# A change to a kernel

A Trainium2 kernel in raw Bass. Each change is traced through the code before it is run; then its result is given, and at the end why.

## The inputs

From the reference program:

~~~python
kernel_name = 'mk_cond_resid_d1_seqx_r2_324d77'
_drawn_inputs = setup_inputs
def setup_inputs(seed: int=0):
    np.random.seed(seed)
    _w = jnp.asarray
    def _rec_inputs():
        import jax
        import jax.numpy as jnp
        _rk = jax.random.key(seed)
        x = 7.22e-05 + 1 * jax.random.normal(jax.random.fold_in(_rk, 1), (16, 512, 1024), jnp.float32)
        _lenS = 512 - jax.random.randint(jax.random.fold_in(_rk, 7), (16,), 0, max(1, 512 // 4) + 1, jnp.int32)
        _lenS2 = 512 - jax.random.randint(jax.random.fold_in(_rk, 8), (16,), 0, max(1, 512 // 4) + 1, jnp.int32)
        cond_2048 = jax.random.bernoulli(jax.random.fold_in(_rk, 11), 0.5063, (16, 1024)).astype(jnp.float32)
        return (x, cond_2048)
    x, cond_2048 = _rec_inputs()
    def _L0_cond_setup():
        import jax, jax.numpy as jnp
        import numpy as np
        NH = 8
        NEG = -1e+30
        key = jax.random.key(seed)
        k1, k2, k3, k4 = jax.random.split(key, 4)
        B, D, T = (4, 512, 1024)
        x = jax.random.normal(k1, (B, D, T), dtype=jnp.float32)
        mask = jax.random.randint(k2, (B, T), 0, 2).astype(jnp.float32)
        lim = float(np.sqrt(6.0 / (D + D)))
        Wq = jax.random.uniform(k3, (D, D), dtype=jnp.float32, minval=-lim, maxval=lim)
        Wo = jax.random.uniform(k4, (D, D), dtype=jnp.float32, minval=-lim, maxval=lim)
        return {'x': x, 'mask': mask, 'Wq': Wq, 'Wo': Wo}
    _L0_cond_all = _L0_cond_setup()
    _L0_cond_in = {k: v for k, v in _L0_cond_all.items() if k in ('Wq', 'Wo')}
    del _L0_cond_all
    return {'x': x, 'cond_2048': cond_2048, 'L0_cond_Wq': _L0_cond_in['Wq'], 'L0_cond_Wo': _L0_cond_in['Wo']}
def setup_inputs(seed=0):
    import zlib
    import numpy as np
    out = dict(_drawn_inputs(seed))
    spreads = {}
    factors = {}
    for name, (base, spread) in spreads.items():
        noise = np.random.default_rng([zlib.crc32(name.encode()), seed]).standard_normal(out[name].shape)
        drawn = base * np.exp(spread * noise) if base else spread * noise
        out[name] = jnp.asarray(drawn.astype(out[name].dtype))
    for name, factor in factors.items():
        out[name] = (out[name] * factor).astype(out[name].dtype)
    return out
~~~

## The kernel

This version passes the check below. Parts that the changes do not touch are left out, as marked.

~~~python
from contextlib import ExitStack
import concourse.bass as bass
from concourse import mybir
P = 128
F32 = mybir.dt.float32
F32R = mybir.dt.float32r
BF16 = mybir.dt.bfloat16
F16 = mybir.dt.float16
I32 = mybir.dt.int32
ALU = mybir.AluOpType
ACT = mybir.ActivationFunctionType
AX = mybir.AxisListType
HEADS = 8
DK = 64
PAIRS = HEADS // 2
NEG = -1e30
SLOTS = 4
OPA, OPB, OPY, OPX = range(4)
PAIR_STEPS = [
    ((0, 0), (0, 1), "proj", (2, 1)), ((0, 3), (0, 4), "proj", (3, 0)), ((1, 0), (1, 1), "proj", (3, 1)),
    ((1, 3), (1, 4), "out", 0), ((2, 0), (2, 1), "out", 1), ((2, 3), (2, 4), "out", 2), ((3, 0), (3, 1), "out", 3),
    ((3, 3), (3, 4), "out", 4),
    ((4, 3), (4, 3), "proj", (4, 0)), ((4, 4), (4, 4), "proj", (4, 1)), ((5, 3), (5, 4), "proj", (5, 0)),
    ((6, 0), (6, 1), "proj", (5, 1)), ((7, 0), (7, 1), "proj", (6, 0)), ((7, 3), (7, 4), "w", 0)]
V_STEPS = {1: ((0, 2, 1), (0, 3, 0)), 2: ((4, 0, 0), (4, 0, 1)), 3: ((5, 0, 0), (5, 1, 0)), 4: ((6, 3, 0), (6, 4, 0))}
XT_STEPS = [(1, 2, 1), (2, 2, 1), (3, 2, 1), (4, 1, 0), (4, 2, 1)]
XBAR_STEP = (6, 2, 1)
LAST_W_AT = ((6, 4), (7, 0))
LAST_W_PART_AT = [(7, 1, 1), (7, 2, 0), (7, 4, 0), (7, 4, 0), (7, 4, 1)]
MT_AT = 1
CTX_HIGH_AT = {(0, 4): 3, (4, 1): 0, (4, 4): 1, (6, 4): 2}
CTX_LOW_AT = {(1, 1, 0): 3, (4, 4, 0): 0, (5, 1, 0): 1, (7, 1, 0): 2}
RECIPROCAL_AT = [(2, 1), (2, 1), (2, 1), (2, 1)]
SCALE_AT = [(3, 0), (3, 1)]
MASKED_AT = [(0, 0), (0, 1)]
WO_HIGH_AT = [(0, 3), (0, 4), (1, 0), (1, 1)]
WO_LOW_AT = [(1, 3), (1, 4), (2, 0), (2, 1)]
ADD_W_AT = [(0, 0), (0, 1), (0, 3), (0, 4), (1, 0)]
SCATTER_TAIL_AT = [(1, 1), (1, 3), (1, 4), (2, 0), (2, 1)]
GATHER_TAIL_AT = [(2, 3), (2, 4), (3, 0), (3, 1), (3, 3)]
SCATTER_AT = [(3, 4), (4, 0), (4, 1), (5, 0), (5, 1)]
TAIL_SUM_AT = [(4, 3), (4, 4), (5, 2), (5, 3), (5, 4)]
GATHER_AT = [(6, 0), (6, 1), (6, 3), (6, 4), (7, 0)]
SUM_AT = [(7, 1), (7, 2), (7, 3), (7, 4)]
FIRST_SUM_AT = [(0, 0), (0, 1), (0, 3), (0, 4)]
HOT_ROW_AT = [(0, 0), (0, 3), (1, 0), (1, 2), (1, 3), (1, 4), (2, 0), (2, 2), (2, 3), (2, 4), (3, 0), (3, 2), (3, 3), (3, 4)]
ORDER_AT = [(0, 1), (0, 4), (1, 1), (1, 3), (1, 4), (2, 0), (2, 1), (2, 3), (2, 4), (3, 0), (3, 1), (3, 3), (3, 4), (4, 0)]
FULL_PROJ_AT = [(0, 3), (1, 3), (2, 3), (4, 2), (4, 3), (5, 3), (6, 3), (7, 3)]
FULL_PROJ = [(2, 1), (3, 0), (3, 1), (4, 0), (4, 1), (5, 0), (5, 1), (6, 0)]
# ... lines 50 to 82 stand in the diff
IN_PLACE_POOL = {
    (0, 0): [("add_w", -1, 0), ("add_w", -1, 1)], (0, 2): [("scatter", -1, 5)], (0, 4): [("add_w", -1, 2), ("scatter", -1, 6)],
    (1, 0): [("add_w", -1, 3), ("scatter", -1, 7)], (1, 2): [("add_w", -1, 4)], (1, 4): [("scatter", -1, 8), ("scatter", -1, 9)],
    (2, 0): [("gather", 0, 5), ("gather", 0, 6), ("scatter", -1, 0)], (2, 4): [("gather", 0, 7), ("gather", 0, 8)],
    (3, 0): [("gather", 0, 9), ("sum_tokens", 0, 5)], (3, 2): [("scatter", -1, 1)], (3, 4): [("scatter", -1, 2), ("sum_tokens", 0, 6)],
    (4, 0): [("sum_tokens", 0, 7), ("gather", 2, 0)], (4, 2): [("scatter", -1, 3)], (4, 4): [("sum_tokens", 0, 8), ("gather", 2, 1)],
    (5, 0): [("sum_tokens", 0, 9)], (5, 2): [("scatter", -1, 4)], (5, 4): [("gather", 2, 2)],
    (6, 0): [("gather", 2, 3)], (6, 2): [("gather", 2, 4)], (6, 4): [("sum_tokens", 1, 1)],
    (7, 0): [("sum_tokens", 1, 2)], (7, 2): [("sum_tokens", 1, 3)], (7, 4): [("sum_tokens", 1, 4)]}
class Form:
    def __init__(self, name, NT, R, T, NP, NA, split, steps=()):
        self.name, self.NT, self.R, self.T = name, NT, R, T
        self.C = NT * R
        self.H = self.C // 2
        self.NTALL = -(-T // R)
        self.RL = T - R * (self.NTALL - 1)
        self.NTAIL = self.NTALL - NT
        self.NB = 3 if split else 2
        self.NP, self.NA = NP, NA
        self.split = split
        self.keeps_q = split and self.C <= 540
        self.steps = steps
        self.in_place = bool(steps)
        self.SU = len(steps) if steps else 2 * NT
        pieces = [piece for _, group in steps for piece in group]
        self.spare_red = sum(len(steps[j][1]) for j in REDUCE_ORDER[:REDUCE_ORDER.index(SPARE) + 1]) if steps else 0
        self.max_ends = [max((i + 1 for i, piece in enumerate(piece for j in REDUCE_ORDER for piece in steps[j][1]) if piece[0] == k),
                             default=0) for k in range(NT)] if steps else []
        self.EU = len(pieces) if steps else 2 * NT
        self.step_ends = [sum(len(group) for _, group in steps[:j + 1]) for j in range(len(steps))]
        self.tile_ends = [max((i + 1 for i, piece in enumerate(pieces) if piece[0] == k), default=2 * k + 2) for k in range(NT)]
        self.values_at = {2: [(1, k) for k in range(NT)]} if split else \
            {k: [(0, k - 1) if k else (1, NT - 1)] for k in range(NT)}
    def rows(self, k):
        return self.RL if k == self.NTALL - 1 else self.R
def in_place_jobs(has_prev, has_next):
    table = {(h, slot): [] for h in range(HEADS) for slot in range(1, 9)}
    for h, jobs in IN_PLACE_JOBS.items():
        for slot, name, arg, chunks in jobs:
            if name == "out" and not has_prev or name == "xT" and not has_next or not has_prev and (name, arg) in (("proj", (1, 1)), ("V", (0, 0)), ("V", (0, 1))):
                continue
            if name in ("proj", "V") and arg[0] >= PAIRS and not has_next:
                continue
            if has_prev or chunks is None or len(chunks) == 4:
                table[h, slot].append((0, name, arg, chunks))
            elif chunks[-1] == 3:
# ... lines 129 to 135 stand in the diff
        if h > 0 or has_prev:
            table[h, 4].insert(0, (0, "L", h - 1, None))
    if not has_prev:
        for i, at in enumerate(IN_PLACE_ORDER_AT):
            table[at].append((0, "order", 2 + i, None))
    return table
def misc_jobs(form, has_prev, has_next):
    NT = form.NT
    if form.in_place:
        return in_place_jobs(has_prev, has_next)
    table = {(h, k): [] for h in range(HEADS) for k in range(NT)}
    def whole(part, name, arg, at):
        table[at].append((part, name, arg, None))
    def in_chunks(name, arg, first, last):
        if first == last:
            table[first] += [(0, name, arg, (0, 1)), (1, name, arg, (2, 3))]
        else:
            table[first] += [(0, name, arg, (0,)), (1, name, arg, (1,))]
            table[last] += [(0, name, arg, (2,)), (1, name, arg, (3,))]
    if form.split:
        for h in range(HEADS):
            if h > 0 or has_prev:
                whole(1, "L", h - 1, (h, 2))
        for pair, places in V_STEPS.items():
            if pair < PAIRS or has_next:
                for i, (h, k, part) in enumerate(places):
                    whole(part, "V", (pair, i), (h, k))
        for first, last, name, arg in PAIR_STEPS:
            if (has_prev if name == "out" else name == "w" or arg[0] < PAIRS or has_next):
                in_chunks(name, arg, *(LAST_W_AT if name == "w" and not has_next else (first, last)))
        if has_next:
            for k, (h, at, part) in enumerate(XT_STEPS):
                whole(part, "xT", k, (h, at))
        whole(XBAR_STEP[2], "xbar", 0, XBAR_STEP[:2])
        if not has_prev:
            for i, at in enumerate(ORDER_AT):
                whole(0, "order", 2 + i, at)
        for h in range(HEADS):
            if h < HEADS - 1 or has_next:
                whole(1, "mT", h + 1, (h, MT_AT))
        for jobs in table.values():
            jobs.sort(key=lambda entry: entry[0])
        return table
    for h in range(HEADS):
        if h % 2 == 1 and (h < 7 or has_next):
            whole(0, "V", ((h + 1) // 2, 0), (h, 0))
            whole(0, "V", ((h + 1) // 2, 1), (h, 1))
# ... lines 183 to 187 left out
    for at, pair in zip(FULL_PROJ_AT, FULL_PROJ):
        if at < (4, 0) or has_next:
            in_chunks("proj", pair, at, at)
    if has_next:
        for k in range(NT):
            whole(1, "xT", k, (3, k))
    whole(0, "xbar", 0, (7, 1))
# ... lines 195 to 197 left out
    for jobs in table.values():
        jobs.sort(key=lambda entry: entry[0])
    return table
def pool_jobs(form, has_prev, has_next, has_third):
    NT, NTAIL = form.NT, form.NTAIL
    table = {(h, k): [] for h in range(HEADS) for k in range(NT)}
# ... lines 204 to 239 left out
    scatters = [steps[steps.index(at) + 2] for at in FULL_OUT_AT]
    gathers = [max(steps[steps.index(at) + 2], (1, 4)) for at in scatters]
# ... lines 242 to 253 left out
    table = {(h, k, a): [] for h in range(HEADS) for k in range(form.NT) for a in range(2)}
# ... lines 255 to 268 left out
def front_jobs(form):
    if form.in_place:
        return ([("xT", k, -1) for k in range(form.NT)] + [("proj", (0, 0), 0), ("proj", (0, 1), 0)]
                + [("V", (0, 0), 0), ("V", (0, 1), 0), ("proj", (1, 0), 0), ("order", 1, 0), ("proj", (1, 1), 0)]
                + [("first", 0, 0)] + [("mT", (0, part), 0) for part in range(len(ROW_PARTS))])
    return ([("xT", k, -1) for k in range(form.NT)] + [("proj", (0, 0), 0), ("proj", (0, 1), 0)]
            + [("V", (0, 0), 0), ("V", (0, 1), 0), ("proj", (1, 0), 0)]
            + ([("order", 1, 0)] if form.split else []) + [("proj", (1, 1), 0)]
            + [("proj", (2, 0), 0), ("mT", 0, 0)])
def tail_jobs(form):
    return [("L", -1, 0)] + ([] if form.split else [("out", k, 0) for k in range(form.NT)])
def with_banks(form, batches):
    def bankless(name):
        return form.split and not form.in_place and name == "mT"
    def give(ended, busy, soon):
        order = [k for k, job in ended if k not in busy]
        jobs = dict(ended)
        bank = order[-1] if soon and jobs[order[0]] and jobs[order[0]][0] == "L" else order[0]
        return bank, jobs[bank]
    def end(bank, job, ended):
        return [entry for entry in ended if entry[0] != bank] + [(bank, job)]
# ... lines 290 to 323 left out
        table, ended = give_table(misc_jobs(form, b > 0, b < batches - 1), ended if b == 0 else one_later(ended))
# ... lines 325 to 334 left out
def attention_kernel(nc, x_rows, mask_t, wq, wqT, woT, out_rows, B, T, D):
# ... lines 336 to 340 left out
    with ExitStack() as ctx:
# ... lines 342 to 349 left out
        S = ST + MX
# ... lines 351 to 369 left out
        proj_ready, v_ready, mT_ready = sem("proj_ready"), sem("v_ready"), sem("mT_ready")
# ... lines 371 to 376 left out
        mx_red, mcol_done, mrow_done, lo_done = sem("mx_red"), sem("mcol_done"), sem("mrow_done"), sem("lo_done")
# ... lines 378 to 401 left out
        for f, t in zip(forms, tensors):
# ... lines 403 to 439 left out
            keep("V", [P, 2, f.NT, P], F32)
# ... lines 441 to 499 left out
        def _(sp):
# ... lines 501 to 503 left out
            def body(f, t, plan):
                NT, R = f.NT, f.R
                def copy_operands(s, h):
                    slot, r0, stage = h % SLOTS, DK * (h % 2), (h // 2) % 2
# ... lines 508 to 511 left out
                    for op, half, src in ((OPA, 0, hi), (OPA, 1, lo), (OPB, 0, hi), (OPB, 1, hi), (OPY, 0, hi),
                                          (OPX, 0, lo)):
                        sp.dma_start(t["ops"][DK * half:DK * half + DK, slot, op, :].bitcast(F32),
                                     src.bitcast(F32)).then_inc(
                                       put_max_ops[slot] if op in (OPA, OPB) else put_score_ops[slot], 16)
                def put_max_row(s, h):
                    wait_alone(sp, mrow_done, s + 1, sp_passed)
# ... lines 519 to 653 left out
        def _(act):
            act.wait_ge(consts_made, 8)
            def body(f, t, plan):
# ... lines 657 to 681 left out
                def job(name, arg, bank, b, par):
                    if name == "xT":
# ... lines 684 to 689 left out
                    elif name == "xbar":
# ... lines 691 to 698 left out
                    elif name == "proj":
# ... lines 700 to 703 left out
                        for slot in ((2 * g) % SLOTS, (2 * g + 1) % SLOTS):
                            at_least(act, put_max_ops[slot], 64 * (2 * b + g // 2))
                            at_least(act, put_score_ops[slot], 32 * (2 * b + g // 2))
# ... lines 707 to 711 left out
                    elif name == "V":
# ... lines 713 to 717 left out
                        nc.scalar.copy(t["V"][:R, g % 2, 4 * part:4 * part + n, :],
# ... lines 719 to 729 left out
                def row_part(h, part, s, bank):
# ... lines 731 to 733 left out
                    nc.scalar.copy(t["ops"][DK:DK + 1, h % SLOTS, OPX, R * first:R * past],
                                   MB[bank][0:1, 0:R * (past - first)]).then_inc(mrow_done, 1)
                def max_row(h, b, s, bank):
# ... lines 737 to 739 left out
                    nc.scalar.copy(t["mrow"][:, h % 2, :], row).then_inc(mrow_done, 1)
# ... lines 741 to 759 left out
                    nc.scalar.add_instruction(mybir.InstLoadActFuncSet(
                        name=nc.get_next_instruction_name(), act_func_set_id=EXP_AND_LN))
                for k in range(f.NA):
                    zero_masked(0, k)
                if f.split:
                    keep_G(0, MX[0])
                for name, arg, bank, before in plan[0]:
                    if name == "mT" and f.in_place:
                        row_part(0, arg[1], 0, bank)
                    elif name == "mT":
                        max_row(0, 0, 0, bank)
                    elif name not in ("order", "first"):
                        job(name, arg, bank, 0 if name in ("proj", "V") else -1, 1)
                    if f.split and (name, arg) == ("xT", NT - 1):
                        keep_G(1, MX[1])
                    if f.in_place and (name, arg) == ("V", (0, 0)):
                        keep_G(2, ST[1])
                    if f.in_place and (name, arg) == ("proj", (1, 0)):
                        keep_G(3, ST[2])
                if f.split and not f.in_place:
                    keep_G(2, ST[0])
                    keep_G(3, ST[1])
                if f.split:
                    act.wait_ge(idx_made, 2)
                def exponentials(s, h, b, j, scores):
                    pieces = f.steps[j][1]
                    act.wait_ge(s_ready, f.SU * s + SCORE_ORDER.index(j) + 1)
                    for i, (k, q0, q1, c0) in enumerate(pieces):
                        n = NT * s + k
                        at_least(act, pv_done, n - f.NP + 1)
                        old = n - f.NP
                        at_least(act, pacc_step, (NT - 1) * (old // NT) + max(old % NT, 1))
                        nc.scalar.activation(t["Pt"][:R, n % f.NP, q0:q1],
                                             scores[:R, c0:c0 + q1 - q0], ACT.Exp,
                                             bias=t["kbias"][:R, b, k:k + 1], scale=SCALE).then_inc(exp_done, 1)
                def batch_in_place(b, par, table, has_prev, has_next):
                    def finish(h, slot):
                        for part, name, arg, chunks, bank, before, ends in table[h, slot]:
                            if not ends:
                                continue
                            if name == "L":
                                keep_sums(HEADS * b + arg, bank)
                            elif name == "mT":
                                row_part(arg[0], arg[1], HEADS * b + arg[0], bank)
                            elif name not in ("order", "first", "second"):
                                job(name, arg, bank, b, par)
                    for h in range(HEADS):
# ... lines 807 to 813 stand in the diff
                            if j == 3 and has_next and 2 <= h < 2 + f.NA:
                                zero_masked(b + 1, h - 2)
                            if not has_prev and h in (0, 1) and j in (1, 4):
                                wo_high(2 * h + (j == 4))
                            if j == 1 and h in IN_PLACE_CTX_HIGH_AT:
                                pair = IN_PLACE_CTX_HIGH_AT[h]
                                if pair < PAIRS - 1:
                                    ctx_high(b, pair)
                                elif has_prev:
                                    ctx_high(b - 1, pair)
                        for slot in (6, 7, 8):
                            finish(h, slot)
                def batch(b, par, table, has_prev, has_next):
                    if f.in_place:
                        batch_in_place(b, par, table, has_prev, has_next)
                        return
                    for h in range(HEADS):
                        s = HEADS * b + h
                        for k in range(NT):
                            if k == 1 and not f.split and (h > 0 or has_prev):
                                keep_ctx(s - 1, h - 1)
                            n = NT * s + k
                            at_least(act, pv_done, n - f.NP + 1)
                            ko, so = k - f.NP, s
                            while ko < 0:
                                ko, so = ko + NT, so - 1
                            at_least(act, pacc_step, (NT - 1) * so + max(ko, 1))
                            for half in range(2):
                                act.wait_ge(s_ready, 2 * n + half + 1)
                                nc.scalar.activation(t["Pt"][:R, (NT * s + k) % f.NP, half * H:half * H + H],
                                                     ST[(2 * (NT * h + k) + half) % 3][:R, 0:H], ACT.Exp,
                                                     bias=t["kbias"][:R, b, k:k + 1],
                                                     scale=SCALE).then_inc(exp_done, 1)
                            for part, name, arg, chunks, bank, before, ends in table[h, k]:
                                if not ends:
                                    continue
                                if name == "L":
                                    keep_sums(s - 1, bank)
                                elif name == "mT":
                                    max_row(arg, b, s + 1, bank)
                                elif name != "order":
                                    job(name, arg, bank, b, par)
                            if f.split and not has_prev and (h, k) in WO_HIGH_AT:
                                wo_high(WO_HIGH_AT.index((h, k)))
                            if f.split and (h, k) in CTX_HIGH_AT:
                                pair = CTX_HIGH_AT[h, k]
                                if pair < PAIRS - 1:
# ... lines 861 to 863 left out
                            if has_next and (h, k) in masked_at(f):
                                zero_masked(b + 1, masked_at(f).index((h, k)))
# ... lines 866 to 874 left out
        def _(dve):
# ... lines 876 to 898 left out
            def body(f, t, plan):
# ... lines 900 to 974 left out
                def reduce_step(s, h, j, scores):
                    turn = REDUCE_ORDER.index(j)
                    dve.wait_ge(mx_ready, f.SU * s + turn + 1)
                    for k, q0, q1, c0 in f.steps[j][1]:
                        seen = sum(piece[0] == k for i in REDUCE_ORDER[:turn] for piece in f.steps[i][1])
# ... lines 980 to 989 left out
                def job(name, arg, bank, b, par, s):
                    if name == "proj":
# ... lines 992 to 997 left out
                    elif name == "order":
# ... lines 999 to 1001 left out
                    elif name == "xT" and f.split:
# ... lines 1003 to 1092 left out
                    nc.vector.tensor_tensor(t["idx"][:R, 1:],
                                            ST[2][:R, NTALL:B * NTALL].rearrange("p (b i) -> p b i", b=B - 1),
                                            t["boff"][:R, 1:], ALU.add).then_inc(idx_made, 1)
                if f.in_place:
                    nc.vector.memset(t["mxp"][:, :, NT - 1, 2:3], -3e38).then_inc(pad_set, 1)
                for name, arg, bank, before in plan[0]:
                    if name == "mT" and f.in_place:
                        if arg[1] == 0:
                            for j in REDUCE_ORDER[3:]:
                                reduce_step(0, 0, j, S[f.steps[j][0]])
                        column_part(0, 0, arg[1])
                    elif name == "mT":
                        for m in range(2 * NT):
                            reduce_max(0, 0, m)
                    elif name == "first":
                        for j in REDUCE_ORDER[:2]:
                            reduce_step(0, 0, j, S[f.steps[j][0]])
                        reduce_step(0, 0, SPARE, MB[bank])
                    job(name, arg, bank, -1 if name == "xT" else 0, 1 if name == "xT" else 0, 0)
                    if f.split and (name, arg) == ("xT", NT - 1):
                        move_tables()
                    if f.split and (name, arg) == ("proj", (0, 0)):
                        hot_tiles(t["late_hot_tile"])
                    if f.split and (name, arg) == ("proj", (0, 1)):
                        hot_row_of(1)
                if not f.in_place:
                    for m in range(2 * NT):
                        reduce_max(1, 1, m)
                def batch_in_place(b, par, table, has_prev, has_next):
                    def finish(h, slot, names):
                        for part, name, arg, chunks, bank, before, ends in table[h, slot]:
                            if ends and name in names:
                                job(name, arg, bank, b, par, 0)
                    for h in range(HEADS):
                        s = HEADS * b + h
                        ahead = h < HEADS - 1 or has_next
                        for j, step in enumerate(REDUCE_ORDER):
                            slot = SCORE_ORDER.index(step) + 1
                            if step != SPARE:
                                finish(h, slot, ("out",))
                            if ahead:
                                if step == SPARE:
                                    bank = next(entry[4] for entry in table[h, 3] if entry[1] == "first")
                                reduce_step(s + 1, h + 1, step, MB[bank] if step == SPARE else S[f.steps[step][0]])
                                if step in COLUMN_AFTER:
                                    column_part(s + 1, h + 1, COLUMN_AFTER[step])
                            if step != SPARE:
# ... lines 1140 to 1156 stand in the diff
                            alone("w_part", k, b, par, 0)
                def batch(b, par, table, has_prev, has_next):
                    if f.in_place:
                        batch_in_place(b, par, table, has_prev, has_next)
                        return
                    extras = vector_jobs(f, has_prev, has_next)
                    late = []
                    for h in range(HEADS):
                        s = HEADS * b + h
                        for k in range(NT):
                            for a in range(2):
                                if h < HEADS - 2 or has_next:
                                    reduce_max(s + 2, h + 2, 2 * k + a)
                                done = [j for j in table[h, k] if j[1] in ("proj", "out", "xT", "order") and j[6]]
                                due = [j for j in done if j[0] == 0] if a == 1 else late
                                for part, name, arg, chunks, bank, before, ends in due:
                                    job(name, arg, bank, b, par, s - 1)
                                if a == 1:
                                    late = [j for j in done if j[0] == 1]
                                for name, arg in extras[h, k, a]:
                                    alone(name, arg, b, par, h - 1)
                                if f.split and not has_prev and a == 0 and (h, k) in HOT_ROW_AT:
                                    hot_row_of(2 + HOT_ROW_AT.index((h, k)))
                    assert not late
                def tail(jobs):
                    for name, arg, bank, before in jobs:
                        job(name, arg, bank, B, B % 2, HEADS * B - 1)
                        if name == "L":
                            if f.in_place:
                                correct(HEADS * B - 1, bank)
                                normalize(HEADS * B - 1)
                            else:
                                for quarter in range(4):
                                    alone("reciprocal", quarter, B, B % 2, -1)
                            for half in range(2):
                                alone("scale", half, B, B % 2, -1)
                            if f.split:
                                alone("ctx_low", PAIRS - 1, B, B % 2, -1)
                    if f.split:
                        for k, bank in enumerate(MX + ST):
                            finish_last(k, bank)
                run_batches(dve, f, plan, batch, tail)
            fitting_form(dve, body)
        @block.tensor
        def _(pe):
            pe.wait_ge(consts_made, 8)
            pe.wait_ge(mask_cast, 1)
# ... lines 1204 to 1210 left out
            def body(f, t, plan):
                NT, R, C, H, NTALL = f.NT, f.R, f.C, f.H, f.NTALL
                def order(b, bank, col):
# ... lines 1214 to 1225 left out
                order(0, ST[0], slice(0, NTALL))
# ... lines 1227 to 1235 left out
                else:
                    for k in range(KD):
                        at_least(pe, g_kept, k - 1)
                        make_G(k, MB[k % 2], range(KD))
                    pe.wait_ge(onehots_made, TT + 2)
                    for i in range(1, B):
                        order(i, ST[2], slice(i * NTALL, i * NTALL + NTALL))
                    pe.wait_ge(g_kept, KD)
                    pe.wait_ge(wqT_loaded, 16)
                def tile_cols(i):
                    return slice(R * i, R * i + R)
                def half_cols(i):
                    return slice(H * i, H * i + H)
                def pair_cols(i):
                    return slice(P * i, P * i + P)
                def max_scores(s, s4, h, m):
                    ops = t["ops"][:, h % SLOTS]
                    if m == 0:
                        pe.wait_ge(put_max_ops[h % SLOTS], 64 * (s4 + 1))
                    at_least(pe, mx_red, 2 * NT * s + m - 1)
                    nc.tensor.matmul(MX[m % 2][:R, 0:H], ops[:, OPA, tile_cols(m // 2)], ops[:, OPB, half_cols(m % 2)],
                                     start=True, stop=True).then_inc(mx_ready, 1)
                def scores(s, s2, h, k):
                    ops = t["ops"][:, h % SLOTS]
                    if k == 0:
                        pe.wait_ge(put_score_ops[h % SLOTS], 32 * (s // SLOTS + 1))
                        pe.wait_ge(mrow_put[h % 2], 16 * (s2 + 1))
                    banks, count = [], 2 * NT * HEADS
                    for half in range(2):
                        u = 2 * (NT * h + k) + half
                        banks.append(ST[u % 3])
                        last_user = u - 3 if u >= 3 else next(v for v in range(-1, -4, -1) if (count + v - u) % 3 == 0)
                        at_least(pe, exp_done, 2 * NT * (s - h) + last_user + 1)
                        nc.tensor.matmul(banks[half][:R, 0:H], ops[:, OPA, tile_cols(k)], ops[:, OPB, half_cols(half)],
                                         start=True, stop=False)
                    for half in range(2):
                        nc.tensor.matmul(banks[half][:R, 0:H], ops[:, OPY, tile_cols(k)], ops[:, OPX, half_cols(half)],
                                         start=False, stop=True).then_inc(s_ready, 1)
                def first_product(s, s4, h, j):
                    bank, pieces = f.steps[j]
                    ops = t["ops"][:, h % SLOTS]
                    if j == 0:
                        pe.wait_ge(put_max_ops[h % SLOTS], 64 * (s4 + 1))
                    at_least(pe, exp_done, f.EU * (s - 1) + f.step_ends[j])
                    for i, (k, q0, q1, c0) in enumerate(pieces):
                        last = nc.tensor.matmul(S[bank][:R, c0:c0 + q1 - q0], ops[:, OPA, tile_cols(k)], ops[:, OPB, q0:q1],
                                                start=(i == 0), stop=True, skip_group_check=True)
                    last.then_inc(mx_ready, 1)
                def second_product(s, h, j):
                    bank, pieces = f.steps[j]
# ... lines 1286 to 1293 stand in the diff
                    last.then_inc(s_ready, 1)
                def spare_piece(h, mb, both):
                    (k, q0, q1, c0), = f.steps[SPARE][1]
                    ops = t["ops"][:, h % SLOTS]
                    last = nc.tensor.matmul(mb[:R, c0:c0 + q1 - q0], ops[:, OPA, tile_cols(k)], ops[:, OPB, q0:q1],
                                            start=True, stop=not both)
                    if both:
                        last = nc.tensor.matmul(mb[:R, c0:c0 + q1 - q0], ops[:, OPY, tile_cols(k)], ops[:, OPX, q0:q1],
                                                start=False, stop=True)
                    last.then_inc(s_ready if both else mx_ready, 1)
                def values(s, tiles):
                    h, p = s % HEADS, s // 2
                    for k in tiles:
                        if k == 0:
                            pe.wait_ge(v_kept, 2 * p + 2)
                            at_least(pe, ctx_done, s)
                            pe.wait_ge(exp_done, f.EU * (s + 1))
                        for half in range(2):
                            last = nc.tensor.matmul(CT[DK * half:DK * half + DK, 0:H],
                                                    t["V"][:R, (h // 2) % 2, k, DK * (h % 2):DK * (h % 2) + DK],
                                                    t["Pt"][:R, (NT * s + k) % f.NP, half_cols(half)],
                                                    start=(k == 0), stop=(k == NT - 1))
                        last.then_inc(pv_done, 1)
                def times_values(s, p, h, k):
                    if k == 0:
                        at_least(pe, ctx_done if f.split else ct_kept, s)
                        at_least(pe, v_kept, 2 * p + 2)
                        if f.split:
                            at_least(pe, mrow_done, min(s + 3, HEADS * B))
                    for half in range(2):
                        pe.wait_ge(exp_done, 2 * (NT * s + k) + half + 1)
                        last = nc.tensor.matmul(CT[DK * half:DK * half + DK, 0:H],
                                                t["V"][:R, (h // 2) % 2, k, DK * (h % 2):DK * (h % 2) + DK],
                                                t["Pt"][:R, (NT * s + k) % f.NP, half_cols(half)],
                                                start=(k == 0), stop=(k == NT - 1))
                    last.then_inc(pv_done, 1)
                def bank_left(name, arg, b):
                    if name == "xT":
                        at_least(pe, xlo_done if f.split else xT_kept, NT * (b + 1) + arg + 1)
                    elif name == "xbar":
                        at_least(pe, xbar_kept, b + 1)
                    elif name == "w":
                        at_least(pe, w_kept, b + 1)
                    elif name == "first":
                        at_least(pe, mx_red, f.EU * (HEADS * b + arg) + f.spare_red)
                    elif name == "second":
                        at_least(pe, exp_done, f.EU * (HEADS * b + arg) + f.step_ends[SPARE])
                    elif name == "order":
                        at_least(pe, idx_made, arg + 1)
                    elif name == "proj":
                        at_least(pe, lo_done, 2 * (PAIRS * b + arg[0]) + arg[1] + 1)
                    elif name == "V":
                        at_least(pe, v_kept, 2 * (PAIRS * b + arg[0]) + arg[1] + 1)
                    elif name == "mT" and f.in_place:
                        at_least(pe, mrow_done, 2 * (HEADS * b + arg[0]) + arg[1] + 1)
                    elif name == "mT":
                        at_least(pe, mrow_done, HEADS * b + arg + 1)
# ... lines 1351 to 1366 left out
                def job(name, arg, bank, before, b, par, s, chunks=range(KD)):
# ... lines 1368 to 1370 left out
                    if name == "xT":
# ... lines 1372 to 1376 left out
                    elif name == "order":
                        late_order(arg, mb)
                    elif name in ("first", "second"):
                        spare_piece(arg % HEADS, mb, name == "second")
                    elif name == "xbar":
# ... lines 1382 to 1394 left out
                    elif name == "proj":
# ... lines 1396 to 1403 left out
                    elif name == "V":
# ... lines 1405 to 1424 left out
                    elif name == "mT":
                        pe.wait_ge(mcol_done, s + 1)
                        if f.split:
                            at_least(pe, ctx_done, s - 2)
                            at_least(pe, mrow_done, s)
# ... lines 1430 to 1448 left out
                for (name, arg, bank, before), (_, _, b) in zip(plan[0], front_jobs(f)):
                    if before:
                        bank_left(*before)
                    if f.split and (name, arg) == ("proj", (0, 0)):
                        pe.wait_ge(wlo_done, 1)
                    if name == "mT" and f.in_place and arg[1] == 0:
                        for j in REDUCE_ORDER[3:]:
# ... lines 1456 to 1461 left out
                    if name == "first":
                        pe.wait_ge(g_kept, KD)
                        for j in REDUCE_ORDER[:2]:
                            first_product(0, 0, 0, j)
                    job(name, arg, bank, None, b, b % 2, 0)
                    if f.split and name == "xT" and arg < KD:
                        make_G(1, MX[1], (arg,))
                    if f.in_place and name in ("proj", "V") and arg[0] == 0:
                        make_G(2 + (name == "V"), ST[1 + (name == "V")], (2 * arg[1], 2 * arg[1] + 1))
                if not f.in_place:
                    for m in range(2 * NT):
                        max_scores(1, 0, 1, m)
                        if f.split and m < 2 * KD:
                            if m == 0:
                                at_least(pe, mrow_done, 1)
# ... lines 1477 to 1483 left out
                def batch_in_place(b, par, table, has_prev, has_next):
                    def run(h, slot):
                        for part, name, arg, chunks, bank, before, ends in table[h, slot]:
                            job(name, arg, bank, before, b, par, HEADS * b + (arg if name == "L" else arg[0] if name == "mT" else h),
                                chunks or range(KD))
                    for h in range(HEADS):
# ... lines 1490 to 1494 left out
                        for j in SCORE_ORDER[:5]:
                            second_product(s, h, j)
                        for slot, j in enumerate(SCORE_ORDER[:5], 1):
                            run(h, slot)
                            if (h > 0 or has_prev) and slot <= 3:
                                values(s - 1, ((0, 1), (2,), (3, 4))[slot - 1])
                            next_head(j)
                        for slot in (6, 7, 8):
                            run(h, slot)
# ... lines 1504 to 1588 left out
~~~

## The check

Each version is built for the chip and then run in the instruction-level simulator with its race detector on. The run must end, and the outputs must be finite and agree with the reference within bounds. A version can fail by a data race, a semaphore race, a deadlock, NaN or inf, wrong values, a read of memory that it has not written, or a refusal by the build. The simulator fills memory that was never written with NaN and refuses most reads of bytes that still belong to an earlier tile.

## Change 1, to the kernel above

~~~diff
--- before.py
+++ after.py
@@ -50,33 +50,32 @@
 FULL_OUT_AT = [(0, 5), (0, 5), (0, 6), (0, 6), (0, 7), (0, 7), (1, 1), (1, 3)]
 STEPS_540 = [
     (0, ((0, 0, 270, 0), (1, 0, 242, 270))),
+    (None, ((4, 324, 540, 0),)),
     (1, ((0, 270, 540, 0), (2, 0, 242, 270))),
-    (None, ((4, 324, 540, 0),)),
     (2, ((1, 242, 540, 0), (3, 0, 176, 298))),
     (3, ((2, 242, 540, 0), (3, 176, 352, 298))),
     (4, ((3, 352, 540, 324), (4, 0, 324, 0)))]
-SPARE = 2
+SPARE = 1
 EXP_AND_LN = 6
-REDUCE_ORDER = (0, 1, 2, 3, 4, 5)
-SCORE_ORDER = (0, 1, 3, 4, 5, 2)
+REDUCE_ORDER = (0, 2, 1, 3, 4, 5)
+SCORE_ORDER = (0, 2, 3, 4, 5, 1)
 ROW_PARTS = ((0, 3), (3, 5))
 COLUMN_AFTER = {4: 0, 5: 1}
 IN_PLACE_JOBS = {
-    0: [(2, "V", (0, 0), None), (4, "V", (0, 1), None), (4, "proj", (1, 1), (0,)), (5, "proj", (1, 1), (1, 2)),
-        (6, "proj", (1, 1), (3,)), (6, "proj", (2, 0), (0,)), (7, "proj", (2, 0), (1, 2)), (8, "proj", (2, 0), (3,))],
-    1: [(2, "V", (1, 0), None), (4, "V", (1, 1), None), (4, "proj", (2, 1), (0,)), (5, "proj", (2, 1), (1, 2)),
-        (6, "proj", (2, 1), (3,)), (6, "out", 0, (0,)), (7, "out", 0, (1, 2)), (8, "out", 0, (3,))],
-    2: [(2, "out", 1, (0,)), (4, "out", 1, (1,)), (5, "out", 1, (2,)), (6, "out", 1, (3,)), (6, "out", 2, (0,)),
-        (7, "out", 2, (1, 2)), (8, "out", 2, (3,))],
-    3: [(2, "V", (2, 0), None), (4, "V", (2, 1), None), (4, "proj", (3, 0), (0,)), (5, "proj", (3, 0), (1, 2)),
-        (6, "proj", (3, 0), (3,)), (6, "out", 3, (0,)), (7, "out", 3, (1, 2)), (8, "out", 3, (3,))],
-    4: [(2, "proj", (3, 1), (0, 1)), (4, "proj", (3, 1), (2,)), (5, "proj", (3, 1), (3,)), (5, "out", 4, (0,)),
+    0: [(2, "V", (0, 0), None), (4, "proj", (1, 1), (0,)), (5, "proj", (1, 1), (1, 2)),
+        (6, "proj", (1, 1), (3,)), (6, "V", (0, 1), None), (6, "proj", (2, 0), (0,)), (7, "proj", (2, 0), (1, 2)), (8, "proj", (2, 0), (3,))],
+    1: [(2, "V", (1, 0), None), (4, "proj", (2, 1), (0,)), (5, "proj", (2, 1), (1, 2)), (6, "proj", (2, 1), (3,)),
+        (6, "V", (1, 1), None), (7, "out", 0, (0, 1)), (8, "out", 0, (2, 3))],
+    2: [(2, "out", 1, (0,)), (4, "out", 1, (1,)), (5, "out", 1, (2, 3)), (6, "out", 2, (0, 1)),
+        (7, "out", 2, (2,)), (8, "out", 2, (3,))],
+    3: [(2, "V", (2, 0), None), (4, "proj", (3, 0), (0,)), (5, "proj", (3, 0), (1, 2)), (6, "proj", (3, 0), (3,)),
+        (6, "V", (2, 1), None), (7, "out", 3, (0, 1)), (8, "out", 3, (2, 3))],
+    4: [(2, "proj", (3, 1), (0, 1)), (4, "proj", (3, 1), (2, 3)), (5, "out", 4, (0,)),
         (6, "out", 4, (1,)), (7, "out", 4, (2,)), (8, "out", 4, (3,))],
-    5: [(2, "xT", 0, None), (4, "xT", 1, None), (5, "xT", 2, None), (6, "V", (3, 0), None), (6, "xT", 3, None),
-        (7, "V", (3, 1), None), (7, "xT", 4, None), (8, "xbar", 0, None)],
-    6: [(2, "proj", (4, 0), (0, 1)), (4, "proj", (4, 0), (2, 3)), (5, "proj", (4, 1), (0, 1)), (6, "proj", (4, 1), (2, 3)),
-        (7, "proj", (5, 0), (0, 1)), (8, "proj", (5, 0), (2, 3))],
-    7: [(2, "w", 0, (0,)), (4, "w", 0, (1,)), (5, "w", 0, (2,)), (6, "w", 0, (3,))]}
+    5: [(2, "xT", 0, None), (4, "xT", 1, None), (6, "xT", 2, None), (6, "xbar", 0, None), (7, "xT", 3, None), (8, "xT", 4, None)],
+    6: [(2, "V", (3, 0), None), (4, "proj", (4, 0), (0, 1)), (5, "proj", (4, 0), (2, 3)), (6, "V", (3, 1), None),
+        (6, "proj", (4, 1), (0,)), (7, "proj", (4, 1), (1, 2)), (8, "proj", (4, 1), (3,))],
+    7: [(2, "w", 0, (0,)), (4, "w", 0, (1,)), (5, "w", 0, (2,)), (6, "w", 0, (3,)), (7, "proj", (5, 0), (0, 1)), (8, "proj", (5, 0), (2, 3))]}
 IN_PLACE_ORDER_AT = [(1, 2), (1, 3), (1, 4), (1, 5), (1, 6), (2, 2), (2, 3), (2, 4), (2, 5), (3, 2), (3, 3), (3, 4), (3, 6), (4, 2)]
 IN_PLACE_HOT_ROW_AT = [(0, 0), (0, 2), (1, 2), (1, 3), (1, 4), (1, 5), (2, 0), (2, 2), (2, 3), (2, 4), (2, 5), (3, 2), (3, 3), (3, 4)]
 IN_PLACE_CTX_HIGH_AT = {1: 3, 5: 0, 6: 1, 7: 2}
@@ -129,7 +128,7 @@
                 table[h, slot].append((0, name, arg, None))
         if h < HEADS - 1 or has_next:
             table[h, 3].insert(0, (0, "first", h + 1, None))
-        table[h, 2].insert(0, (0, "second", h, None))
+        table[h, 1].insert(0, (0, "second", h, None))
         if h < HEADS - 1 or has_next:
             table[h, 7].insert(0, (0, "mT", (h + 1, 0), None))
             table[h, 8].insert(0, (0, "mT", (h + 1, 1), None))
@@ -807,7 +806,7 @@
                         s = HEADS * b + h
                         for j in range(len(f.steps)):
                             if j == SPARE:
-                                bank = next(entry[4] for entry in table[h, 2] if entry[1] == "second")
+                                bank = next(entry[4] for entry in table[h, 1] if entry[1] == "second")
                             exponentials(s, h, b, j, MB[bank] if j == SPARE else S[f.steps[j][0]])
                             if j != SPARE:
                                 finish(h, SCORE_ORDER.index(j) + 1)
@@ -1140,17 +1139,19 @@
                                 finish(h, slot, ("proj", "xT", "order"))
                             if j == 4 and (h > 0 or has_prev):
                                 correct(s - 1, next(entry[4] for entry in table[h, 4] if entry[1] == "L"))
+                            if j == 5:
+                                finish(h, 6, ("proj", "out", "xT", "order"))
                             if j == 5 and (h > 0 or has_prev):
                                 normalize(s - 1)
                                 for half in range(2):
                                     alone("scale", half, b, par, h - 1)
                             if not has_prev and (h, j) in IN_PLACE_HOT_ROW_AT:
                                 hot_row_of(2 + IN_PLACE_HOT_ROW_AT.index((h, j)))
-                            if h in IN_PLACE_CTX_HIGH_AT and j == 2:
+                            if h in IN_PLACE_CTX_HIGH_AT and j == 3:
                                 pair = IN_PLACE_CTX_HIGH_AT[h]
                                 if pair < PAIRS - 1 or has_prev:
                                     alone("ctx_low", pair, b, par, h)
-                        for slot in (6, 7, 8):
+                        for slot in (7, 8):
                             finish(h, slot, ("proj", "out", "xT", "order"))
                     if not has_next:
                         for k in range(NT):
@@ -1286,8 +1287,8 @@
                     ops = t["ops"][:, h % SLOTS]
                     if j == 0:
                         pe.wait_ge(put_score_ops[h % SLOTS], 32 * (s // SLOTS + 1))
-                    if j < 2:
-                        pe.wait_ge(mrow_done, 2 * s + j + 1)
+                    if j in SCORE_ORDER[:2]:
+                        pe.wait_ge(mrow_done, 2 * s + SCORE_ORDER.index(j) + 1)
                     for k, q0, q1, c0 in pieces:
                         last = nc.tensor.matmul(S[bank][:R, c0:c0 + q1 - q0], ops[:, OPY, tile_cols(k)], ops[:, OPX, q0:q1],
                                                 start=False, stop=True, skip_group_check=True)
~~~

### Trace

1. Hunks in order.
- `STEPS_540`: the spare piece (4,324,540) moves from index 2 to 1, and bank 1's step from 1 to 2. `SPARE`, `REDUCE_ORDER` and `SCORE_ORDER` are renumbered.
- `IN_PLACE_JOBS`: later V parts move to slot 6, V(3,*) to head 6, xbar before xT 3 and 4, proj(5,0) to head 7. Several out and proj chunks are regrouped.
- "second" is inserted in slot 1 instead of slot 2. The ACT lookup follows.
- DVE: slot 6 finishes at `j == 5` before `normalize`, and ctx_low moves from turn 2 to turn 3.
- PE: the `mrow_done` wait uses `SCORE_ORDER.index(j)`.

2. Derived counts. Pieces per step were 2,2,1,2,2,2 and are now 2,1,2,2,2,2. `step_ends` becomes [2,3,5,7,9,11]; EU stays 11. `spare_red` sums REDUCE_ORDER through SPARE: steps 0,2,1 give 5, as before. `tile_ends` becomes 4,6,8,10,11, built from the same table. No constant disagrees.

3. Does `mx_ready` match DVE's turns? In the front, PE issues `REDUCE_ORDER[:2]` = 0,2, then spare; DVE takes 0,2,SPARE. In a batch, slot 1 ends with `next_head(0)`, slot 2 with `next_head(2)`, slot 3 runs "first", then 3,4,5. DVE waits `f.SU * s + turn + 1` with turns 0,2,1,3,4,5. They agree, taking `next_head` (left out) to issue step j.

4. Does `s_ready` match? PE runs second_product for 0,2,3,4,5 (increments 1 to 5), then run(h,1) issues "second", increment 6. ACT's exponentials run j=0 (wait 1), j=1 (index 5, wait 6), j=2 (wait 2), and so on. Every awaited value is produced before PE reaches slot 1's values, so this closes.

5. Row parts. Step 0 reads columns up to 270, inside part 0 (R=108, columns 0 to 324), and waits 2s+1. Step 2 reads up to 540 and waits `2 * s + SCORE_ORDER.index(j) + 1` = 2s+2. Steps 3 to 5 and the spare follow in PE's queue. Without the hunk, j=2 would wait for nothing; with it, it is covered.

6. Does the spare bank stay consistent? ACT reads `entry[4] for entry in table[h, 1]`, where "second" now sits. DVE reads "first" from `table[h, 3]`, unchanged. Reuse after "second" waits `EU*... + step_ends[SPARE]`, 3 exponentials: two of step 0, one of the spare. ACT issues that spare exponential third, so the count means exactly its read.

7. Can the earlier spare exponential stall PE in a ring? At slot 2, next_head(2) calls first_product(s+1), waiting `exp_done` ≥ 11s + 5, which now includes the spare exponential (k=4). Formerly it was 11s + 4, with k at most 2. The spare exponential waits `pv_done` ≥ n - NP + 1 with n = 5s+4. By slot 2 PE has issued values(s-1) for tiles 0,1,2, so `pv_done` reaches 5(s-1)+3. That needs 5s+5-NP ≤ 5s-2, or NP ≥ 7. With NP 5 or 6 the new code would lock at the second head. NP's value stands in left-out lines. This stays open, the main risk. At NP=10 the wait reaches back to head s-2, whose products are complete.

8. `pacc_step` for the same exponential counts tiles of an earlier head, whose accumulation needs that head's exponentials. No dependency on head s appears in the printed lines.

9. V moves. values(s-1) at tile 0 waits `v_kept` ≥ 2p+2. V(0,1) in head 0 slot 6 precedes values of head 0, run in head 1 slot 1. V(1,1) in head 1 slot 6 precedes head 3; V(2,1) in head 3 slot 6 precedes head 5; V(3,1) in head 6 slot 6 precedes head 7 slot 1. Overwrites: V(3,*) takes pair 1's half, last read for head 3 during head 4. V(1,*) takes the previous pair 3's half, read during head 0, before head 1. Both are behind PE order.

10. V(3,*) now follows all of xT's writes in head 5. Is xT single? The old table already ran V(3,0) after xT 0 to 2; the calls carry `par`, and the front uses par 1 for batch 0's xT. But `par` picks no half of `xcT`, which is one buffer; V reads `q`, not `xcT`, so its place after xT does no harm.

11. xbar before xT 3 and 4. `bank_left` counts it as b+1 and it runs even without a next batch, so it belongs to batch b, not to the new xT. Its body is left out. Its user w starts in head 7, after it.

12. proj(5,0) in head 7. The sequence (4,0),(4,1),(5,0), then next (1,1) keeps `lo_done` in order. Its operands serve next heads 2 and 3, first needed at the end of head 1. The ACT wait is `64 * (2*b + g//2)` = 64(2b+2) on slots 2 and 3, met by the copies for heads 6 and 7. In batch 0, chunk lists ending in 3 become whole jobs; (2,3) and (3,) both qualify.

13. DVE slot 6 before `normalize`. Could PE's slot 6 need `normalize(s-1)`? In head 0, proj(1,1) is first in slot 6. In head 5, xT 2 may take L's bank; L's release lines are left out. In the old table that xT 2 sat in slot 5, also finished before `normalize`, after L in slot 4 and xT 1. The old version passed, so L's release does not need it. `correct` runs at turn 4, before. CT is released in head order, and the in-place mT in slot 7 asks for `mcol_done`, not `ctx_done`.

14. ctx_high on ACT follows exponential j=1; ctx_low on DVE comes at turn 3. At head 1 both precede out 0 in slots 7 and 8, whose chunk 3 needs pair 3. At head 5, pair 0 is renewed after out 4 ended in head 4 slot 8. Turn 3 lies later than turn 2, so DVE reaches it with less waiting.

15. Double finishing: slot 6 is taken out of DVE's closing loop, now (7, 8), so no job runs twice. The order jobs at (1,6) and (3,6) still fall between slots 5 and 7, keeping `idx_made` ascending. The name tuple at slot 6 includes "out".

16. Weighing: orders, counts and banks agree. The riskiest access is the spare exponential's early write to Pt, closed against races by the `pacc_step` wait together with `at_least(act, pv_done, n - f.NP + 1)`. Whether that wait also avoids a ring turns on NP ≥ 7. A pass is the likelier forecast, with deadlock as the alternative.

Verdict before the run: it passes the check (chance of passing: 69 in 100).

### Result

The version passed the check.

## Why change 1 passed

A near version failed with a data race:

~~~text
RaceCondition: Single-core race (core 0)
READ(small_ops) without proper synchronization with prior op WRITE(small_ops) which is Activation instruction #30, but this READ is only synchronized with Activation instructions through #29.
Prior Instruction I-15867 : ACT TensorCopy wait:S[mT_ready]>=2 out=[dt.float32r@small_ops_set+554904:[[8640, 1], [1, 216]]] in=[dt.float32@misc0_set:[[512, 1], [1, 216]]]  update:S[mrow_done]++1
[cut]
~~~

From that version to this one:

~~~diff
--- before.py
+++ after.py
@@ -1288,6 +1288,6 @@
                     if j == 0:
                         pe.wait_ge(put_score_ops[h % SLOTS], 32 * (s // SLOTS + 1))
-                    if j < 2:
-                        pe.wait_ge(mrow_done, 2 * s + j + 1)
+                    if j in SCORE_ORDER[:2]:
+                        pe.wait_ge(mrow_done, 2 * s + SCORE_ORDER.index(j) + 1)
                     for k, q0, q1, c0 in pieces:
                         last = nc.tensor.matmul(S[bank][:R, c0:c0 + q1 - q0], ops[:, OPY, tile_cols(k)], ops[:, OPX, q0:q1],
~~~

The change renumbers the steps: `SCORE_ORDER` becomes (0, 2, 3, 4, 5, 1), so the second step that PE issues is j=2, bank 1's step with pieces (0, 270, 540, 0) and (2, 0, 242, 270). Its second product reads `ops[:, OPX, q0:q1]` up to column 540. ACT writes that row in two parts, `ROW_PARTS = ((0, 3), (3, 5))`; with R=108 the second part is columns 324 to 540, 216 wide.

The line that keeps it right is `if j in SCORE_ORDER[:2]:` with `2 * s + SCORE_ORDER.index(j) + 1`: j=0 waits for 2s+1, j=2 for 2s+2, and later steps follow in PE's queue.

The near version kept `if j < 2`. The spare, j=1, never goes through `second_product`, so only j=0 waited, for the first part. The message fits: the unsynchronized write is an ACT TensorCopy of 216 columns that increments `mrow_done`, and the read is covered only "through #29", one short of #30. The part of the message shown does not print the reading instruction; in the printed code j=2's matmul is the first in PE's queue to read those columns. The only differing lines are that wait. The deciding rule comes from the code and the message: each reader must be ordered after the write of the columns it needs, here by a wait for the count its columns need, or by following such a wait in its engine's queue.

On a chip. No chip run of this version is shown, and a pass in the simulator leaves that open.

The trace in hindsight. The forecast was right; step 5 decided it, naming the exact wait. Step 5's "Without the hunk, j=2 would wait for nothing" is true of j=2's own call; j=0's wait of 2s+1 still precedes it in PE's queue, and what was missing was 2s+2. Step 12 has false words. Step 12 says that the operands of next heads 2 and 3 are "first needed at the end of head 1"; on the reading of `next_head` that steps 3 and 7 use, `first_product` of head 2 already waits for them in slot 1 of head 1. That does no harm, since `proj` (1,1) ends in slot 6 of head 0. Step 7 rested on the unprinted NP; the pass settles that no ring locks in the simulated run. Steps 3, 8, 11 and 13 leaned on left-out lines (`next_head`, accumulation, xbar, L's release); the pass supports them for that run. Step 13 also used the old version's pass as a closure.

To carry over. When steps of a hand-synchronized kernel are renumbered, check each wait whose condition or count uses the raw step index, and recompute which producer part each step's columns need.
